# A change to a kernel

A Trainium2 kernel in raw Bass. Each change is traced through the code before it is run; then its result is given, and at the end why.

## The inputs

From the reference program:

~~~python
kernel_name = 'mk_vit_tower_d1_tok_img768_r4_f95233'
~~~

The reference program's inputs, by name, type and shape:

~~~text
x: float32 [64, 3, 96, 96]
L0_tok_proj_w: float32 [192, 768]
L0_tok_proj_b: float32 [192]
L0_tok_cls_token: float32 [1, 1, 192]
L0_tok_pos_embedding: float32 [1, 37, 192]
L0_attn_W_lin: float32 [576, 192]
L0_attn_b_lin: float32 [576]
L0_attn_conv_w: float32 [576, 1, 3]
L0_attn_conv_b: float32 [576]
L0_attn_W_out: float32 [192, 192]
L0_attn_b_out: float32 [192]
L0_attn_h_param: float32 [2, 192, 512]
L0_attn_win_b: float32 [1, 192, 1]
L0_attn_alphas: float32 [1, 192, 1]
L0_attn_Bmat: float32 [2, 1, 192, 1]
L0_ffn_weights_in: float32 [21, 192]
L0_ffn_weights_out: float32 [21, 192]
~~~

## The kernel

This version passes the check below.

~~~python
from contextlib import ExitStack
import numpy as np
import concourse.bass as bass
from concourse import mybir
F32 = mybir.dt.float32
ALU = mybir.AluOpType
ACT = mybir.ActivationFunctionType
AX_X = mybir.AxisListType.X
IMAGES = 64
CHANNELS_IN, SIDE, PATCH = 3, 96, 16
PATCHES = (SIDE // PATCH) ** 2
SEQ = PATCHES + 1
POS = 40
TILE_IMAGES = 3
ROWS = TILE_IMAGES * POS
TILES = -(-IMAGES // TILE_IMAGES)
SLOTS = TILES * TILE_IMAGES
D = 192
KDIM = CHANNELS_IN * PATCH * PATCH
KCH = KDIM // 128
GROUPS = 3
DG = D // GROUPS
ORDERS = 2
ZC = (ORDERS + 1) * D
ZCH = [(c, min(128, ZC - c)) for c in range(0, ZC, 128)]
EPS = 1e-5
MAXLEN = 512
NODES = 21
TREE = 31
BATCH = 4
USLOTS = 3 * BATCH
STEPS = [list(range(t, min(t + BATCH, TILES))) for t in range(0, TILES, BATCH)]
SPARE_STEPS = [3, 5]
PITCH = 2 * POS
STRIP = (DG - 1) * PITCH + POS
BLK = 8
NBLK = DG // BLK
LATE = 3
HALVES = [sum(STEPS[:LATE], []), sum(STEPS[LATE:], [])]
def build(nc, xT, wproj, posb, wlinA, wlinB, convw, woutA, woutB, filt, fpar, lags, ident, wffi, wffo, out):
    ctx = ExitStack()
    with ctx:
        def sb(name, shape):
            return ctx.enter_context(nc.sbuf_tensor(name, shape, F32))
        def sem(name):
            return ctx.enter_context(nc.semaphore(name))
        bank = [ctx.enter_context(nc.psum_tensor(f"bank{i}", [128, 512], F32)) for i in range(8)]
        ident_sb = sb("ident_sb", [128, 128])
        wproj_sb = sb("wproj_sb", [128, KCH, D])
        pos_sb = sb("pos_sb", [ROWS, D])
        wlinA_sb = sb("wlinA_sb", [128, ZC])
        wlinB_sb = sb("wlinB_sb", [128, ZC])
        convw_sb = sb("convw_sb", [128, len(ZCH), 4])
        woutA_sb = sb("woutA_sb", [128, D])
        woutB_sb = sb("woutB_sb", [128, D])
        wffi_sb = sb("wffi_sb", [128, 2, NODES])
        wffo_sb = sb("wffo_sb", [128, D])
        neghalf = sb("neghalf", [ROWS, BATCH])
        xbuf = sb("xbuf", [128, BATCH, KCH * ROWS])
        h = sb("h", [ROWS, TILES, D])
        u = sb("u", [ROWS, USLOTS, D])
        stats = sb("stats", [ROWS, 2, 6])
        mv = sb("mv", [ROWS, TILES, 2])
        vareps = sb("vareps", [ROWS, BATCH])
        rstd = sb("rstd", [ROWS, TILES])
        uTA = sb("uTA", [128, 2, BATCH * ROWS])
        uTB = sb("uTB", [128, 2, BATCH * ROWS])
        zc = sb("zc", [128, 2, len(ZCH), BATCH * ROWS])
        nmax = sb("nmax", [ROWS, TILES, ORDERS])
        esum = sb("esum", [ROWS, TILES, ORDERS])
        rsum = sb("rsum", [ROWS, TILES, ORDERS])
        stage = sb("stage", [ROWS, BATCH, GROUPS, ORDERS + 1, DG])
        posb_sb = stage[:, 0].rearrange("p g a d -> p (g a d)")[:, 0:2 * D].rearrange("p (a d) -> p a d", a=2)
        X3 = sb("X3", [ROWS, SLOTS, ORDERS + 1, DG])
        filt_sb = sb("filt_sb", [128, 2, ORDERS, 2 * POS])
        fpar_sb = sb("fpar_sb", [128, 2, 4])
        lags_sb = sb("lags_sb", [128, POS])
        env = sb("env", [128, 2, POS])
        fabs = sb("fabs", [128, 2, ORDERS, POS])
        rnorm = sb("rnorm", [128, ORDERS, POS])
        ones_sb = sb("ones_sb", [128, 128])
        scratch = nc.dram_tensor("filter_rows", [ORDERS, D + 1, PITCH], F32, kind="Internal").ap()
        toep0_sb = sb("toep0_sb", [128, DG * ROWS])
        toep = [toep0_sb[0:ROWS, :].rearrange("p (a b) -> p a b", b=ROWS), sb("toep1_sb", [ROWS, DG, ROWS])]
        late_slots = SLOTS - -(-STRIP // ((ORDERS + 1) * DG))
        strip = [toep[1][:, :, :].rearrange("p a b -> p (a b)")[:, 0:STRIP],
                 X3[:, late_slots:, :, :].rearrange("p b a d -> p (b a d)")[:, 0:STRIP]]
        xflat = xbuf[:, :, :].rearrange("p a b -> p (a b)")
        AHEAD = DG * ROWS // (KCH * ROWS)
        def images(t):
            if t < BATCH:
                return xbuf[:, t, :]
            if t < BATCH + AHEAD:
                return toep0_sb[:, (t - BATCH) * KCH * ROWS:(t - BATCH + 1) * KCH * ROWS]
            return xbuf[:, (t - AHEAD) % BATCH, :]
        def images_free(queue, t):
            if t >= BATCH + AHEAD:
                before = t - AHEAD - BATCH if t < AHEAD + 2 * BATCH else t - BATCH
                queue.wait_ge(tok_ready, before + 1)
        zflat = zc[:, 0].rearrange("p a b -> p (a b)")
        ytmp = [zflat[0:ROWS, k * 512:(k + 1) * 512].rearrange("p (b d) -> p b d", d=BLK) for k in range(2)]
        spare = xflat[0:ROWS, 4 * ROWS:4 * ROWS + BATCH * (ORDERS + 1) * D].rearrange(
            "p (t g a d) -> p t g a d", t=BATCH, g=GROUPS, a=ORDERS + 1)
        vTA = [xflat[:, k * ROWS:(k + 1) * ROWS] for k in range(2)]
        vTB = [xflat[:, (2 + k) * ROWS:(3 + k) * ROWS] for k in range(2)]
        n2TA, n2TB = uTA, uTB
        tflat = toep0_sb[0:ROWS, :]
        used = [0]
        def part(n):
            used[0] += n
            return tflat[:, used[0] - n:used[0]]
        act_ = [part(len(ts) * NODES).rearrange("p (t n) -> p t n", n=NODES) for ts in HALVES]
        sgn = [part(len(ts) * 15).rearrange("p (t n) -> p t n", n=15) for ts in HALVES]
        reach = [part(len(ts) * (TREE + 1)).rearrange("p (t n) -> p t n", n=TREE + 1) for ts in HALVES]
        coef = [part(len(ts) * (TREE + 1)).rearrange("p (t n) -> p t n", n=TREE + 1) for ts in HALVES]
        q = [part(len(ts) * 8).rearrange("p (t n) -> p t n", n=8) for ts in HALVES]
        last = [part(len(ts) * 6).rearrange("p (t n) -> p t n", n=6) for ts in HALVES]
        sums = [part(len(ts) * 2).rearrange("p (t n) -> p t n", n=2) for ts in HALVES]
        coefT = sb("coefT", [128, 2, BATCH * ROWS])
        warm = coefT[:, :, :].rearrange("p a b -> p (a b)")
        WARM_START, WARM_MOVE = 2, (3, 3, 4, 2)
        warm_ready = sem("warm_ready")
        w_first = [sem(f"w_first{k}") for k in range(2)]
        w_pos = sem("w_pos")
        w_rest = sem("w_rest")
        w_late = sem("w_late")
        w_filt = sem("w_filt")
        x_in = [sem(f"x_in{t}") for t in range(TILES)]
        const_ready = sem("const_ready")
        ones_ready = sem("ones_ready")
        pos_ready = sem("pos_ready")
        tok_ready = sem("tok_ready")
        h_ready = sem("h_ready")
        st_ready = sem("st_ready")
        mv_ready = sem("mv_ready")
        ve_ready = sem("ve_ready")
        rstd_ready = sem("rstd_ready")
        u_ready = sem("u_ready")
        uT_ready = sem("uT_ready")
        uT_copied = sem("uT_copied")
        z_ready = sem("z_ready")
        tap2_ready = sem("tap2_ready")
        tap1_ready = sem("tap1_ready")
        zc_ready = sem("zc_ready")
        xs_ready = sem("xs_ready")
        v_ready = sem("v_ready")
        max_ready = sem("max_ready")
        exp_ready = sem("exp_ready")
        rsum_ready = sem("rsum_ready")
        gate_ready = sem("gate_ready")
        gate_last = sem("gate_last")
        vtok_ready = sem("vtok_ready")
        moved = [sem(f"moved{k}") for k in range(4)]
        moved_pool = sem("moved_pool")
        moved_act = sem("moved_act")
        env_exp = sem("env_exp")
        filt_step = sem("filt_step")
        norm_all = sem("norm_all")
        filt_saved = sem("filt_saved")
        toep_made = sem("toep_made")
        toep_in = [sem(f"toep_in{i}") for i in range(ORDERS)]
        y_ready = sem("y_ready")
        gated = sem("gated")
        v_added = sem("v_added")
        wout_ready = sem("wout_ready")
        vT_ready = sem("vT_ready")
        vT_copied = sem("vT_copied")
        o_ready = sem("o_ready")
        h2_ready = sem("h2_ready")
        st2_ready = sem("st2_ready")
        mv2_ready = sem("mv2_ready")
        ve2_ready = sem("ve2_ready")
        rstd2_ready = sem("rstd2_ready")
        n2_ready = sem("n2_ready")
        n2T_ready = sem("n2T_ready")
        n2T_copied = sem("n2T_copied")
        logit_ready = sem("logit_ready")
        gelu_ready = sem("gelu_ready")
        tree = sem("tree")
        coef_ready = sem("coef_ready")
        cT_ready = sem("cT_ready")
        cT_copied = sem("cT_copied")
        ffn_ready = sem("ffn_ready")
        f_copied = sem("f_copied")
        out_early = sem("out_early")
        out_ready = sem("out_ready")
        stored = sem("stored")
        BACK = {1: [0], 2: [1], 3: [2, 3]}
        BLOCKS_AT = {(2 + n // 3, n % 3 * 2): [n] for n in range(ORDERS * GROUPS)}
        def back(g, c):
            return [STEPS[g][k] for k in BACK.get(c, []) if 0 <= g and k < len(STEPS[g])]
        def at(g, k):
            return STEPS[g][k:k + 1] if 0 <= g < len(STEPS) and k >= 0 else []
        def pairs_of(g):
            return list(range(STEPS[g][0] // 2, STEPS[g][-1] // 2 + 1))
        def turned_in(g, c):
            return pairs_of(g)[c - 2:c - 1] if g < len(STEPS) and c >= 2 else []
        def turned_behind(t):
            p = (t - BATCH - 3) // BATCH * 2 + (t - BATCH - 3) % BATCH
            return [p] if t >= BATCH + 3 and (t - BATCH - 3) % BATCH < 2 else []
        def logits_behind(t):
            return [t // BATCH - 2] if t >= 2 * BATCH and t % BATCH == 1 else []
        PAIRS = [[ts[k], ts[k + 1]] for ts in STEPS for k in range(0, len(ts), 2)]
        def staged(t):
            return (spare if t // BATCH in SPARE_STEPS else stage)[:, t % BATCH:]
        def slot_free(queue, t):
            step = t // BATCH
            if step == SPARE_STEPS[0]:
                queue.wait_ge(tok_ready, TILES)
            elif step:
                p = (t - BATCH * (2 if step > SPARE_STEPS[0] else 1)) // 2
                queue.wait_ge(moved[p % 4], 16 * len(PARTS) * (p // 4 + 1))
        def strips(queue, i):
            queue.wait_ge(filt_saved, 16 * 3)
            for g in range(GROUPS):
                src = bass.AP(scratch.tensor, (i * (D + 1) + g * DG + 1) * PITCH - (POS - SEQ), [[1, POS], [1, STRIP]])
                queue.dma_start(strip[i][g * POS:(g + 1) * POS, :], src).then_inc(toep_in[i], 16)
        EARLY = LATE * BATCH // 2
        f_sb = [toep[1][:, :, :].rearrange("p a b -> p (a b)")[:, k * 2 * D:(k + 1) * 2 * D] for k in range(EARLY)]
        def f_rows(p):
            return h[:, 2 * p:2 * p + 2].rearrange("p t d -> p (t d)")
        def added(queue, p):
            if p < EARLY:
                queue.wait_ge(out_early, p + 1)
            else:
                queue.wait_ge(out_ready, p - EARLY + 1)
        PARTS = [(j, g) for j in range(TILE_IMAGES) for g in range(GROUPS)]
        POOL_PARTS = {len(PAIRS) - 3: 3, len(PAIRS) - 2: 3, len(PAIRS) - 1: 3}
        ACT_PARTS = {len(PAIRS) - 2: 3, len(PAIRS) - 1: 3}
        SP_PARTS = {p: len(PARTS) - POOL_PARTS.get(p, 0) - ACT_PARTS.get(p, 0) for p in range(len(PAIRS))}
        DVE_SCALES = STEPS[-2][0]
        def move(queue, p, parts, signal):
            if 2 * p < DVE_SCALES:
                queue.wait_ge(gate_ready, 2 * p + 2)
            else:
                queue.wait_ge(gate_last, 2 * p + 2 - DVE_SCALES)
            queue.wait_ge(vtok_ready, 2 * p + 2)
            t0 = 2 * p
            if TILE_IMAGES * (t0 + 2) > late_slots:
                queue.wait_ge(toep_made, ORDERS * GROUPS)
            for j, g in parts:
                queue.dma_start(
                    X3[g * POS:(g + 1) * POS, TILE_IMAGES * t0 + j:TILE_IMAGES * (t0 + 1) + j + 1:TILE_IMAGES]
                    .rearrange("p b a d -> p b (a d)"),
                    staged(t0)[j * POS:(j + 1) * POS, 0:2, g].rearrange("p t a d -> p t (a d)"),
                ).then_inc(signal, 16)
        def f_bank(p):
            return bank[(3, 0, 1, 4)[p % 4]]
        def cT_bank(g):
            return bank[5 if g % 2 else 7]
        THREE = len(ZCH) * (len(STEPS) - 2)
        def z_bank(n):
            return bank[4 + n % 2] if n < THREE else bank[(0, 4, 5)[(n - THREE) % 3]]
        def v_bank(t):
            return bank[1 if t % 2 else 7]
        def xs_bank(t):
            return bank[3 if t % 2 else 6]
        def tok_bank(t):
            return bank[t % 2 if t < 2 * BATCH else 0]
        def y_block(n):
            return bank[[0, 1, 4, 5][n % 4]][0:ROWS, :].rearrange("p (b d) -> p b d", d=BLK)
        block = ctx.enter_context(nc.Block())
        @block.sync
        def _(sp):
            sp.dma_start(wproj_sb[:, 0:KCH // 2, :], wproj[:, 0:KCH // 2]).then_inc(w_first[0], 16)
            def load(t):
                sp.dma_start(images(t), xT[t]).then_inc(x_in[t], 16)
            load(0)
            sp.dma_start(wproj_sb[:, KCH // 2:, :], wproj[:, KCH // 2:]).then_inc(w_first[1], 16)
            sp.dma_start(posb_sb, posb).then_inc(w_pos, 16)
            for t in STEPS[0][1:]:
                load(t)
            for dst, src in ((ident_sb[:, :], ident), (wlinA_sb[:, :], wlinA), (wlinB_sb[:, :], wlinB),
                             (convw_sb[:, :, :], convw)):
                sp.dma_start(dst, src).then_inc(w_rest, 16)
            for t in range(BATCH, BATCH + AHEAD):
                load(t)
            for dst, src in ((woutA_sb[:, :], woutA), (woutB_sb[:, :], woutB),
                             (wffi_sb[:, :, :], wffi), (wffo_sb[:, :], wffo)):
                sp.dma_start(dst, src).then_inc(w_late, 16)
            sp.wait_ge(filt_step, 9)
            rows = scratch.rearrange("i r l -> r i l")
            sp.dma_start(rows[1:129], filt_sb[:, 0]).then_inc(filt_saved, 16)
            sp.dma_start(rows[129:D + 1], filt_sb[0:64, 1]).then_inc(filt_saved, 16)
            sp.dma_start(rows[0:1], filt_sb[127:128, 1]).then_inc(filt_saved, 16)
            for i in range(ORDERS):
                strips(sp, i)
            for p in range(len(PAIRS)):
                move(sp, p, PARTS[:SP_PARTS[p]], moved[p % 4])
            for p in range(len(PAIRS)):
                added(sp, p)
                sp.dma_start(out[:, 2 * p:2 * p + 2, :], h[:, 2 * p:2 * p + 2, :]).then_inc(stored, 16)
            sp.wait_ge(stored, 16 * len(PAIRS))
        @block.gpsimd
        def _(pool):
            for dst, src in ((filt_sb[:, :, :, :], filt), (fpar_sb[:, :, :], fpar), (lags_sb[:, :], lags)):
                pool.dma_start(dst, src).then_inc(w_filt, 16)
            nc.gpsimd.memset(neghalf[:, :], -0.5).then_inc(const_ready, 1)
            nc.gpsimd.memset(zc[:, :, :, :], 0.0).then_inc(const_ready, 1)
            nc.gpsimd.memset(ones_sb[:, :], 1.0).then_inc(const_ready, 1)
            def rsqrt(g, mv_sem, ve_sem, out_sem):
                ts = STEPS[g]
                pool.wait_ge(mv_sem, ts[-1] + 1)
                nc.gpsimd.tensor_scalar(vareps[:, 0:len(ts)], mv[:, ts[0]:ts[-1] + 1, 1], EPS, None,
                                        ALU.add).then_inc(ve_sem, 1)
                pool.wait_ge(ve_sem, g + 1)
                nc.gpsimd.tensor_tensor(rstd[:, ts[0]:ts[-1] + 1], vareps[:, 0:len(ts)], neghalf[:, 0:len(ts)],
                                        ALU.pow).then_inc(out_sem, 1)
            pool.wait_ge(const_ready, 3)
            rsqrt(0, mv_ready, ve_ready, rstd_ready)
            rsqrt(1, mv_ready, ve_ready, rstd_ready)
            rsqrt(2, mv_ready, ve_ready, rstd_ready)
            def softmax_scale(t):
                pool.wait_ge(exp_ready, 2 * t + 2)
                pool.wait_ge(rsum_ready, t + 1)
                for i in range(ORDERS):
                    s = staged(t)[:, 0, :, i, :]
                    ins = nc.gpsimd.tensor_scalar(s, s, rsum[:, t, i:i + 1], None, ALU.mult)
                ins.then_inc(gate_ready, 1)
            for g in range(len(STEPS)):
                if STEPS[g][0] < DVE_SCALES:
                    for t in STEPS[g]:
                        if g + 3 < len(STEPS) and t == STEPS[g][len(STEPS[g + 3]) - 1]:
                            rsqrt(g + 3, mv_ready, ve_ready, rstd_ready)
                        softmax_scale(t)
            for p, n in POOL_PARTS.items():
                move(pool, p, PARTS[len(PARTS) - n:], moved_pool)
            for g in range(len(STEPS)):
                rsqrt(g, mv2_ready, ve2_ready, rstd2_ready)
            for p in range(EARLY):
                pool.wait_ge(f_copied, p + 1)
                nc.gpsimd.tensor_tensor(f_rows(p), f_rows(p), f_sb[p], ALU.add).then_inc(out_early, 1)
        @block.scalar
        def _(act):
            def evac_T(src, pair, ready, copied, dstA, dstB):
                act.wait_ge(ready, pair + 1)
                half, c = 2 * pair // BATCH % 2, (2 * pair % BATCH) * ROWS
                nc.scalar.copy(dstA[:, half, c:c + 2 * ROWS], src[0:128, 0:2 * ROWS]).then_inc(copied, 1)
                nc.scalar.copy(dstB[0:64, half, c:c + 2 * ROWS], src[0:64, 2 * ROWS:4 * ROWS]).then_inc(copied, 1)
            act.wait_ge(w_filt, 16 * 3)
            for c in range(2):
                nc.scalar.activation(env[:, c], lags_sb[:, :], ACT.Exp, scale=fpar_sb[:, c, 0:1]).then_inc(env_exp, 1)
            act.wait_ge(w_rest, 16 * 4)
            act.wait_ge(const_ready, 3)
            def last_tap(g, c):
                n = len(ZCH) * g + c
                m, imgs = ZCH[c][1], len(STEPS[g]) * TILE_IMAGES
                act.wait_ge(z_ready, n + 1)
                if g >= 2 and c == 0:
                    act.wait_ge(v_ready, STEPS[g - 1][0])
                dst = zc[0:m, g % 2, c, 0:imgs * POS].rearrange("p (b l) -> p b l", l=POS)[:, :, 0:SEQ]
                src = z_bank(n)[0:m, 0:imgs * SEQ].rearrange("p (b l) -> p b l", l=SEQ)
                nc.scalar.activation(dst, src, ACT.Identity, bias=convw_sb[0:m, c, 3:4],
                                     scale=convw_sb[0:m, c, 2:3]).then_inc(tap2_ready, 1)
            def blocks(n):
                i, g = divmod(n, GROUPS)
                act.wait_ge(toep_in[i], 16 * GROUPS)
                if i:
                    act.wait_ge(toep_made, GROUPS)
                else:
                    act.wait_ge(tok_ready, BATCH + AHEAD)
                src = bass.AP(strip[i].tensor, strip[i].offset + POS - 1,
                              [list(strip[i].ap[0]), [PITCH, DG], [-1, POS]])
                nc.scalar.activation(toep[i][:, :, g * POS:(g + 1) * POS], src, ACT.Identity,
                                     scale=lags_sb[0:ROWS, SEQ + g:SEQ + g + 1]).then_inc(toep_made, 1)
            def exponentials(t):
                act.wait_ge(max_ready, t + 1)
                slot_free(act, t)
                for i in range(ORDERS):
                    nc.scalar.activation(
                        staged(t)[:, 0, :, i, :],
                        xs_bank(t)[0:ROWS, i * D:(i + 1) * D].rearrange("p (g d) -> p g d", g=GROUPS),
                        ACT.Exp, bias=nmax[:, t, i:i + 1], accum_out=esum[:, t, i:i + 1]).then_inc(exp_ready, 1)
            def u_evac(p):
                evac_T(bank[2], p, uT_ready, uT_copied, uTA, uTB)
            def load(t):
                images_free(act, t)
                act.dma_start(images(t), xT[t]).then_inc(x_in[t], 16)
            for t in range(BATCH + AHEAD, AHEAD + 2 * BATCH):
                load(t)
            for p in pairs_of(0):
                u_evac(p)
            for g in range(len(STEPS) + 1):
                for c in range(len(ZCH)):
                    if g < len(STEPS):
                        last_tap(g, c)
                    for p in turned_in(g + 1, c):
                        u_evac(p)
                    for n in BLOCKS_AT.get((g, c), []):
                        blocks(n)
                    for t in back(g - 1, c - 1 if len(STEPS) - 2 <= g < len(STEPS) else c):
                        exponentials(t)
                    for t in at(g + 3, c - 1):
                        if t >= AHEAD + 2 * BATCH:
                            load(t)
            for p, n in ACT_PARTS.items():
                move(act, p, PARTS[SP_PARTS[p]:SP_PARTS[p] + n], moved_act)
            def vT_evac(t):
                act.wait_ge(vT_ready, t + 1)
                if t >= 2:
                    act.wait_ge(o_ready, t - 1)
                src = bank[t % 2][0:64, 0:3 * ROWS].rearrange("p (j g l) -> p g j l", g=GROUPS, j=TILE_IMAGES)
                for g, dst in enumerate((vTA[t % 2][0:64], vTA[t % 2][64:128], vTB[t % 2][0:64])):
                    nc.scalar.copy(dst.rearrange("p (j l) -> p j l", j=TILE_IMAGES), src[:, g]).then_inc(vT_copied, 1)
            def n2_evac(p):
                evac_T(bank[2], p, n2T_ready, n2T_copied, n2TA, n2TB)
            def gelu(k):
                act.wait_ge(logit_ready, k + 1)
                n = len(HALVES[k])
                logits = bank[3 if k == 0 else 6][0:ROWS, 0:n * NODES].rearrange("p (t n) -> p t n", n=NODES)
                nc.scalar.activation(act_[k], logits, ACT.Gelu).then_inc(gelu_ready, 1)
            def c_evac(g):
                act.wait_ge(cT_ready, g + 1)
                if g >= 2:
                    act.wait_ge(ffn_ready, 2 * (g - 1))
                n = len(STEPS[g]) * ROWS
                nc.scalar.copy(coefT[0:NODES, g % 2, 0:n], cT_bank(g)[0:NODES, 0:n]).then_inc(cT_copied, 1)
            for t in range(TILES):
                vT_evac(t)
                for p in turned_behind(t):
                    n2_evac(p)
                if LATE - 1 in logits_behind(t):
                    gelu(0)
            for p in range(sum(len(turned_behind(t)) for t in range(TILES)), len(PAIRS)):
                n2_evac(p)
            gelu(1)
            c_evac(0)
            for g in range(LATE):
                if g + 1 < LATE:
                    c_evac(g + 1)
                for p in pairs_of(g):
                    act.wait_ge(ffn_ready, p + 1)
                    nc.scalar.copy(f_sb[p], f_bank(p)[0:ROWS, 0:2 * D]).then_inc(f_copied, 1)
            for g in range(LATE, len(STEPS)):
                c_evac(g)
        @block.vector
        def _(dve):
            def tt(o, a, b, op):
                return nc.vector.tensor_tensor(o, a, b, op)
            nc.vector.memset(warm, 0.0).then_inc(warm_ready, 1)
            nc.vector.memset(uTB[64:128, :, :], 0.0).then_inc(ones_ready, 1)
            dve.wait_ge(ones_ready, 1)
            nc.vector.memset(uTB[64:65, :, :], 1.0).then_inc(ones_ready, 1)
            dve.wait_ge(w_pos, 16)
            tt(pos_sb[:, :], posb_sb[:, 0], posb_sb[:, 1], ALU.add).then_inc(pos_ready, 1)
            dve.wait_ge(pos_ready, 1)
            def moments(t, h_sem, st_sem, mv_sem):
                dve.wait_ge(h_sem, t + 1)
                nc.vector.bn_stats(stats[:, t % 2], h[:, t]).then_inc(st_sem, 1)
                dve.wait_ge(st_sem, t + 1)
                nc.vector.bn_aggr(mv[:, t], stats[:, t % 2]).then_inc(mv_sem, 1)
            def embed(t):
                dve.wait_ge(tok_ready, t + 1)
                tt(h[:, t], tok_bank(t)[0:ROWS, 0:D], pos_sb[:, :], ALU.add).then_inc(h_ready, 1)
                moments(t, h_ready, st_ready, mv_ready)
            def normalise(ts, rstd_sem, out_sem):
                for t in ts:
                    dve.wait_ge(rstd_sem, t // BATCH + 1)
                    nc.vector.tensor_scalar(u[:, t % USLOTS], h[:, t], mv[:, t, 0:1], rstd[:, t:t + 1],
                                            ALU.subtract, ALU.mult).then_inc(out_sem, 1)
            def first_taps(g, c):
                n = len(ZCH) * g + c
                m, imgs = ZCH[c][1], len(STEPS[g]) * TILE_IMAGES
                dst = zc[0:m, g % 2, c, 0:imgs * POS].rearrange("p (b l) -> p b l", l=POS)
                src = z_bank(n)[0:m, 0:imgs * SEQ].rearrange("p (b l) -> p b l", l=SEQ)
                dve.wait_ge(tap2_ready, n + 1)
                nc.vector.scalar_tensor_tensor(dst[:, :, 1:SEQ], src[:, :, 0:SEQ - 1], convw_sb[0:m, c, 1:2],
                                               dst[:, :, 1:SEQ], ALU.mult, ALU.add).then_inc(tap1_ready, 1)
                dve.wait_ge(tap1_ready, n + 1)
                nc.vector.scalar_tensor_tensor(dst[:, :, 2:SEQ], src[:, :, 0:SEQ - 2], convw_sb[0:m, c, 0:1],
                                               dst[:, :, 2:SEQ], ALU.mult, ALU.add).then_inc(zc_ready, 1)
            def maxima_and_v(t):
                dve.wait_ge(xs_ready, t + 1)
                nc.vector.tensor_reduce(nmax[:, t, :], xs_bank(t)[0:ROWS, 0:2 * D].rearrange("p (a d) -> p a d", a=2),
                                        AX_X, ALU.max, negate=True).then_inc(max_ready, 1)
                dve.wait_ge(v_ready, t + 1)
                slot_free(dve, t)
                tt(staged(t)[:, 0, :, ORDERS, :], v_bank(t)[0:ROWS, 0:D].rearrange("p (g d) -> p g d", g=GROUPS),
                   u[:, t % USLOTS].rearrange("p (g d) -> p g d", g=GROUPS), ALU.add).then_inc(vtok_ready, 1)
            def inverse_sums(t):
                dve.wait_ge(exp_ready, 2 * t + 2)
                nc.vector.reciprocal(rsum[:, t, :], esum[:, t, :]).then_inc(rsum_ready, 1)
            f = filt_sb[:, :, :, 0:SEQ]
            done = [0]
            def step(*made):
                for ins in made:
                    ins.then_inc(filt_step, 1)
                    done[0] += 1
                dve.wait_ge(filt_step, done[0])
            def filters_windowed():
                fa = fabs[:, :, :, 0:SEQ]
                dve.wait_ge(w_filt, 16 * 3)
                dve.wait_ge(env_exp, 2)
                step(*(nc.vector.scalar_tensor_tensor(
                    f[:, c], env[:, c, 0:SEQ].unsqueeze(1).broadcast_to([128, ORDERS, SEQ]), fpar_sb[:, c, 1:2],
                    f[:, c], ALU.add, ALU.mult) for c in range(2)))
                step(nc.vector.tensor_scalar(fa.rearrange("p c i l -> p (c i) l"),
                                             f.rearrange("p c i l -> p (c i) l"), -1.0, None, ALU.mult))
                step(tt(fa.rearrange("p c i l -> p (c i) l"), fa.rearrange("p c i l -> p (c i) l"),
                        f.rearrange("p c i l -> p (c i) l"), ALU.max))
            def filters_normed():
                dve.wait_ge(norm_all, 1)
                sums_ = bank[3][0:128, 0:ORDERS * SEQ].rearrange("p (i l) -> p i l", i=ORDERS)
                step(nc.vector.reciprocal(rnorm[:, :, 0:SEQ], sums_))
                step(*(tt(f[:, c], f[:, c], rnorm[:, :, 0:SEQ], ALU.mult) for c in range(2)))
                step(*(tt(f[:, c, :, SEQ - 1:SEQ], f[:, c, :, SEQ - 1:SEQ], fpar_sb[:, c, 2:4].unsqueeze(2), ALU.add) for c in range(2)))
            for t in STEPS[0]:
                embed(t)
            filters_windowed()
            normalise(STEPS[0], rstd_ready, u_ready)
            for t in STEPS[1][:2]:
                embed(t)
            filters_normed()
            for t in STEPS[1][2:]:
                embed(t)
            for g in range(len(STEPS) + 1):
                for c in range(len(ZCH)):
                    if g < len(STEPS):
                        first_taps(g, c)
                    for t in at(g + 1, 2 * c - 2) + at(g + 1, 2 * c - 1) if c else []:
                        if t >= USLOTS:
                            dve.wait_ge(vtok_ready, t - USLOTS + 1)
                        normalise([t], rstd_ready, u_ready)
                    for t in back(g - 1, c - 1):
                        inverse_sums(t)
                        if t >= DVE_SCALES:
                            dve.wait_ge(rsum_ready, t + 1)
                            for i in range(ORDERS):
                                e = staged(t)[:, 0, :, i, :]
                                ins = nc.vector.tensor_scalar(e, e, rsum[:, t, i:i + 1], None, ALU.mult)
                            ins.then_inc(gate_last, 1)
                    for t in back(g - 1, c):
                        maxima_and_v(t)
                    for t in at(g + 2, c):
                        embed(t)
            dve.wait_ge(w_late, 16 * 4)
            tt(woutA_sb[:, 0:128], woutA_sb[:, 0:128], ident_sb[:, :], ALU.add).then_inc(wout_ready, 1)
            tt(woutB_sb[0:64, 128:D], woutB_sb[0:64, 128:D], ident_sb[0:64, 0:64], ALU.add).then_inc(wout_ready, 1)
            for k in range(2):
                nc.vector.memset(vTB[k][64:128, :], 0.0).then_inc(wout_ready, 1)
            dve.wait_ge(wout_ready, 4)
            for k in range(2):
                nc.vector.memset(vTB[k][64:65, :], 1.0).then_inc(wout_ready, 1)
            n = 0
            for i in range(ORDERS):
                for k in range(NBLK):
                    dve.wait_ge(y_ready, n + 1)
                    gate = X3[:, 0:IMAGES, i, k * BLK:(k + 1) * BLK]
                    v = X3[:, 0:IMAGES, ORDERS, k * BLK:(k + 1) * BLK]
                    y = y_block(n)
                    tt(ytmp[n % 2], y, gate, ALU.mult).then_inc(gated, 1)
                    dve.wait_ge(gated, n + 1)
                    tt(v, v, ytmp[n % 2], ALU.add).then_inc(v_added, 1)
                    n += 1
            def residual(ts):
                for t in ts:
                    dve.wait_ge(o_ready, t + 1)
                    tt(h[:, t], bank[4 + t % 2][0:ROWS, 0:D], h[:, t], ALU.add).then_inc(h2_ready, 1)
                    moments(t, h2_ready, st2_ready, mv2_ready)
            steps = [0]
            FIRST_WALK = LATE * BATCH + BATCH + 2
            def link(ins):
                ins.then_inc(tree, 1)
                steps[0] += 1
                dve.wait_ge(tree, steps[0])
            def walk(k, part):
                ts = HALVES[k]
                a, s, r, c, qq = act_[k], sgn[k], reach[k], coef[k], q[k]
                nl = NODES - 1
                if part == 0:
                    dve.wait_ge(gelu_ready, k + 1)
                    logits = bank[3 if k == 0 else 6][0:ROWS, 0:len(ts) * NODES].rearrange("p (t n) -> p t n", n=NODES)
                    link(nc.vector.tensor_scalar(s, logits[:, :, 0:15], 0.0, None, ALU.is_gt))
                    nc.vector.tensor_copy(r[:, :, 2:3], s[:, :, 0:1])
                    nc.vector.tensor_scalar(r[:, :, 1:2], s[:, :, 0:1], -1.0, 1.0, ALU.mult, ALU.add)
                    link(tt(c[:, :, 2:3], a[:, :, 0:1], s[:, :, 0:1], ALU.mult))
                    link(tt(c[:, :, 1:2], a[:, :, 0:1], c[:, :, 2:3], ALU.subtract))
                elif part < 4:
                    lo, hi = 2 ** part - 1, 2 ** (part + 1) - 1
                    w = hi - lo
                    right = slice(2 * lo + 2, 2 * hi + 1, 2)
                    left = slice(2 * lo + 1, 2 * hi, 2)
                    tt(r[:, :, right], r[:, :, lo:hi], s[:, :, lo:hi], ALU.mult)
                    link(tt(qq[:, :, 0:w], r[:, :, lo:hi], a[:, :, lo:hi], ALU.mult))
                    tt(r[:, :, left], r[:, :, lo:hi], r[:, :, right], ALU.subtract)
                    link(tt(c[:, :, right], qq[:, :, 0:w], s[:, :, lo:hi], ALU.mult))
                    link(tt(c[:, :, left], qq[:, :, 0:w], c[:, :, right], ALU.subtract))
                elif part == 4:
                    nc.vector.tensor_reduce(sums[k][:, :, 0:1], c[:, :, nl:TREE], AX_X, ALU.add)
                    link(nc.vector.tensor_reduce(sums[k][:, :, 1:2], r[:, :, nl:TREE], AX_X, ALU.add))
                    link(nc.vector.tensor_copy(r[:, :, nl:nl + 1], sums[k][:, :, 1:2]))
                    link(tt(last[k], r[:, :, 15:NODES], a[:, :, 15:NODES], ALU.mult))
                else:
                    link(nc.vector.tensor_reduce(sums[k][:, :, 1:2], last[k], AX_X, ALU.add))
                    link(tt(sums[k][:, :, 0:1], sums[k][:, :, 0:1], sums[k][:, :, 1:2], ALU.add))
                    link(nc.vector.scalar_tensor_tensor(c[:, :, nl:nl + 1], a[:, :, nl:nl + 1], 5.0,
                                                        sums[k][:, :, 0:1], ALU.mult, ALU.add))
                    nc.vector.memset(c[:, :, 0:1], 0.0).then_inc(coef_ready, 1)
            for t in range(TILES):
                residual([t])
                if t and t % BATCH == 0:
                    g = t // BATCH - 1
                    if g >= 3:
                        dve.wait_ge(n2T_ready, STEPS[g - 3][-1] // 2 + 1)
                    normalise(STEPS[g], rstd2_ready, n2_ready)
                if t >= FIRST_WALK:
                    walk(0, t - FIRST_WALK)
            normalise(STEPS[-1], rstd2_ready, n2_ready)
            for part in range(TILES - FIRST_WALK, 6):
                walk(0, part)
            for part in range(6):
                walk(1, part)
            for p in range(EARLY, len(PAIRS)):
                dve.wait_ge(ffn_ready, p + 1)
                tt(f_rows(p), f_bank(p)[0:ROWS, 0:2 * D], f_rows(p), ALU.add).then_inc(out_ready, 1)
        @block.tensor
        def _(pe):
            mm = nc.tensor.matmul
            def warm_up(n, width=512, into=2):
                for _ in range(n):
                    mm(bank[into][:, 0:width], warm[:, 0:128], warm[:, 0:width], start=True, stop=True)
            pe.wait_ge(warm_ready, 1)
            warm_up(WARM_START)
            def embed(t):
                pe.wait_ge(x_in[t], 16)
                if t >= 2 * BATCH:
                    pe.wait_ge(h_ready, t)
                elif t >= 2:
                    pe.wait_ge(h_ready, t - 1)
                for c in range(KCH):
                    if t == 0 and c == KCH // 2:
                        pe.wait_ge(w_first[1], 16)
                    ins = mm(tok_bank(t)[0:ROWS, 0:D], images(t)[:, c * ROWS:(c + 1) * ROWS],
                             wproj_sb[:, c, :], start=(c == 0), stop=(c == KCH - 1))
                ins.then_inc(tok_ready, 1)
            def turn(p, src_sem, ready, copied):
                pe.wait_ge(src_sem, 2 * p + 2)
                if p:
                    pe.wait_ge(copied, 2 * p)
                for k in range(2):
                    s = u[:, (2 * p + k) % USLOTS, :]
                    nc.tensor.transpose(bank[2][0:128, k * ROWS:(k + 1) * ROWS], s[:, 0:128], ident_sb[0:ROWS, 0:ROWS])
                for k in range(2):
                    s = u[:, (2 * p + k) % USLOTS, :]
                    ins = nc.tensor.transpose(bank[2][0:64, (2 + k) * ROWS:(3 + k) * ROWS], s[:, 128:D],
                                              ident_sb[0:ROWS, 0:ROWS])
                ins.then_inc(ready, 1)
            def in_project(g, c):
                n = len(ZCH) * g + c
                (c0, m), imgs = ZCH[c], len(STEPS[g]) * TILE_IMAGES
                pe.wait_ge(uT_copied, STEPS[g][-1] + 1)
                if n == THREE:
                    pe.wait_ge(h_ready, TILES)
                elif n >= 2:
                    pe.wait_ge(zc_ready, n - 2 if n > THREE else n - 1)
                dst = z_bank(n)[0:m, 0:imgs * SEQ].rearrange("p (b l) -> p b l", l=SEQ)
                for w, src, rows, a in ((wlinA_sb, uTA, 128, True), (wlinB_sb, uTB, 128, False)):
                    rhs = src[0:rows, g % 2, 0:imgs * POS].rearrange("p (b l) -> p b l", l=POS)[:, :, 0:SEQ]
                    ins = mm(dst, w[0:rows, c0:c0 + m], rhs, start=a, stop=not a)
                ins.then_inc(z_ready, 1)
            def turn_back(t):
                g = t // BATCH
                pe.wait_ge(zc_ready, len(ZCH) * (g + 1))
                if t >= 2:
                    pe.wait_ge(exp_ready, 2 * (t - 1))
                    pe.wait_ge(vtok_ready, t - 1)
                cols = slice((t % BATCH) * ROWS, (t % BATCH + 1) * ROWS)
                for c in range(3):
                    ins = nc.tensor.transpose(xs_bank(t)[0:ROWS, c * 128:(c + 1) * 128],
                                              zc[:, g % 2, c, cols], ident_sb[:, :])
                ins.then_inc(xs_ready, 1)
                nc.tensor.transpose(v_bank(t)[0:ROWS, 0:128], zc[:, g % 2, 3, cols], ident_sb[:, :])
                nc.tensor.transpose(v_bank(t)[0:ROWS, 128:D], zc[0:64, g % 2, 4, cols],
                                    ident_sb[0:64, 0:64]).then_inc(v_ready, 1)
            pe.wait_ge(w_first[0], 16)
            for t in STEPS[0]:
                embed(t)
            embed(STEPS[1][0])
            pe.wait_ge(filt_step, 4)
            pe.wait_ge(const_ready, 3)
            for c in range(2):
                ins = mm(bank[3][0:128, 0:ORDERS * SEQ].rearrange("p (i l) -> p i l", i=ORDERS), ones_sb[:, :],
                         fabs[:, c, :, 0:SEQ], start=(c == 0), stop=(c == 1))
            ins.then_inc(norm_all, 1)
            for t in STEPS[1][1:]:
                embed(t)
            pe.wait_ge(w_rest, 16 * 4)
            pe.wait_ge(ones_ready, 2)
            for p in range(2):
                turn(p, u_ready, uT_ready, uT_copied)
            for g in range(len(STEPS) + 1):
                for c in range(len(ZCH)):
                    if g < len(STEPS):
                        in_project(g, c)
                    for p in turned_in(g + 1, c):
                        turn(p, u_ready, uT_ready, uT_copied)
                    for t in back(g - 1, c):
                        turn_back(t)
                    for t in at(g + 2, c):
                        embed(t)
            warm_up(WARM_MOVE[0])
            for k in range(2):
                pe.wait_ge(gate_last, TILES - DVE_SCALES - 1 + k)
                warm_up(WARM_MOVE[k + 1])
            for k in (3, 0, 1, 2):
                if k == (len(PAIRS) - 1) % 4:
                    warm_up(WARM_MOVE[3])
                pe.wait_ge(moved[k], 16 * sum(SP_PARTS[p] for p in range(k, len(PAIRS), 4)))
            pe.wait_ge(moved_pool, 16 * sum(POOL_PARTS.values()))
            pe.wait_ge(moved_act, 16 * sum(ACT_PARTS.values()))
            n = 0
            for i in range(ORDERS):
                pe.wait_ge(toep_made, GROUPS * (i + 1))
                for k in range(NBLK):
                    if n >= 4:
                        pe.wait_ge(gated, n - 3)
                    if i:
                        pe.wait_ge(v_added, k + 1)
                    for j in range(BLK):
                        d, wide = k * BLK + j, min(2, BLK - j)
                        ins = mm(y_block(n)[:, :, j:j + wide], toep[i][:, d, :],
                                 X3[:, 0:IMAGES, ORDERS, d:d + wide], start=True, stop=True)
                    ins.then_inc(y_ready, 1)
                    n += 1
            warm_up(1)
            pe.wait_ge(v_added, n)
            pe.wait_ge(wout_ready, 6)
            def v_turn(t):
                if t >= 2:
                    pe.wait_ge(vT_copied, 3 * (t - 1))
                for j in range(TILE_IMAGES):
                    ins = nc.tensor.transpose(bank[t % 2][0:64, j * ROWS:(j + 1) * ROWS],
                                              X3[:, TILE_IMAGES * t + j, ORDERS, :], ident_sb[0:ROWS, 0:ROWS])
                ins.then_inc(vT_ready, 1)
            def project(t):
                pe.wait_ge(vT_copied, 3 * (t + 1))
                if t >= 2:
                    pe.wait_ge(h2_ready, t - 1)
                mm(bank[4 + t % 2][0:ROWS, 0:D], vTA[t % 2], woutA_sb[:, :], start=True, stop=False)
                mm(bank[4 + t % 2][0:ROWS, 0:D], vTB[t % 2], woutB_sb[:, :], start=False, stop=True).then_inc(o_ready, 1)
            def logits(g):
                pe.wait_ge(n2T_copied, STEPS[g][-1] + 1)
                half = 0 if g < LATE else 1
                for t in STEPS[g]:
                    o = (t - HALVES[half][0]) * NODES
                    dst = bank[3 if half == 0 else 6][0:ROWS, o:o + NODES]
                    c = (t % BATCH) * ROWS
                    mm(dst, n2TA[:, g % 2, c:c + ROWS], wffi_sb[:, 0, :], start=True, stop=False)
                    ins = mm(dst, n2TB[:, g % 2, c:c + ROWS], wffi_sb[:, 1, :], start=False, stop=True)
                if g in (LATE - 1, len(STEPS) - 1):
                    ins.then_inc(logit_ready, 1)
            def c_turn(g):
                half = 0 if g < LATE else 1
                pe.wait_ge(coef_ready, half + 1)
                if g >= 2:
                    pe.wait_ge(cT_copied, g - 1)
                for k, t in enumerate(STEPS[g]):
                    ins = nc.tensor.transpose(cT_bank(g)[0:NODES, k * ROWS:(k + 1) * ROWS],
                                              coef[half][:, t - HALVES[half][0], 0:NODES], ident_sb[0:ROWS, 0:ROWS])
                ins.then_inc(cT_ready, 1)
            def tree_out(g):
                pe.wait_ge(cT_copied, g + 1)
                for k, p in enumerate(pairs_of(g)):
                    if p >= 4:
                        if p - 4 < EARLY:
                            pe.wait_ge(f_copied, p - 3)
                        else:
                            pe.wait_ge(out_ready, p - 3 - EARLY)
                    for m in range(2):
                        ins = mm(f_bank(p)[0:ROWS, m * D:(m + 1) * D],
                                 coefT[:, g % 2, (2 * k + m) * ROWS:(2 * k + m + 1) * ROWS],
                                 wffo_sb[:, :], start=True, stop=True)
                    ins.then_inc(ffn_ready, 1)
            turned = 0
            for t in range(TILES):
                v_turn(t)
                if t:
                    project(t - 1)
                if t == TILES - 1:
                    project(t)
                for p in turned_behind(t):
                    turn(p, n2_ready, n2T_ready, n2T_copied)
                    turned += 1
                for g in logits_behind(t):
                    logits(g)
            for g in range(TILES // BATCH - 1, len(STEPS)):
                for p in pairs_of(g):
                    if p >= turned:
                        warm_up(1, 256, into=7)
                        turn(p, n2_ready, n2T_ready, n2T_copied)
                warm_up(1, 256, into=7)
                logits(g)
            for lot in (range(LATE), range(LATE, len(STEPS))):
                c_turn(lot[0])
                for g in lot:
                    if g + 1 in lot:
                        c_turn(g + 1)
                    tree_out(g)
_SHAPE_OUT = [ROWS, TILES, D]
def _laid_out(i):
    a = {k: np.asarray(v) for k, v in i.items()}
    side = SIDE // PATCH
    f = np.float32
    p = a["x"].reshape(IMAGES, CHANNELS_IN, side, PATCH, side, PATCH).transpose(0, 2, 4, 1, 3, 5)
    x = np.zeros((SLOTS, POS, KDIM), f)
    x[:IMAGES, 1:SEQ] = p.reshape(IMAGES, PATCHES, KDIM)
    xT = x.reshape(TILES, ROWS, KCH, 128).transpose(0, 3, 2, 1).reshape(TILES, 128, KCH * ROWS)
    wproj = a["L0_tok_proj_w"].T.reshape(KCH, 128, D).transpose(1, 0, 2)
    posb = np.zeros((TILE_IMAGES, POS, 2, D), f)
    posb[:, :SEQ, 0] = a["L0_tok_pos_embedding"][0]
    posb[:, 0, 1] = a["L0_tok_cls_token"][0, 0]
    posb[:, 1:SEQ, 1] = a["L0_tok_proj_b"]
    wl = a["L0_attn_W_lin"].T
    wlinB = np.zeros((128, ZC), f)
    wlinB[:64], wlinB[64] = wl[128:], a["L0_attn_b_lin"]
    cw = np.zeros((len(ZCH) * 128, 4), f)
    cw[:ZC, 0:3], cw[:ZC, 3] = a["L0_attn_conv_w"][:, 0], a["L0_attn_conv_b"]
    convw = cw.reshape(len(ZCH), 128, 4).transpose(1, 0, 2)
    wo = a["L0_attn_W_out"].T
    woutB = np.zeros((128, D), f)
    woutB[:64], woutB[64] = wo[128:], a["L0_attn_b_out"]
    filt = np.zeros((2 * 128, ORDERS, 2 * POS), f)
    filt[:D, :, 0:SEQ] = a["L0_attn_h_param"][:, :, :SEQ].transpose(1, 0, 2)[:, :, ::-1]
    fpar = np.zeros((2 * 128, 4), f)
    fpar[:D, 0], fpar[:D, 1] = a["L0_attn_alphas"].reshape(D), a["L0_attn_win_b"].reshape(D)
    fpar[:D, 2:4] = a["L0_attn_Bmat"].reshape(ORDERS, D).T
    lags = np.zeros((128, POS), f)
    lags[:, :SEQ] = (np.arange(SEQ, dtype=f) / f(MAXLEN - 1)).astype(f)[::-1]
    lags[:ROWS, SEQ:] = np.arange(ROWS)[:, None] // POS == np.arange(GROUPS)
    wi = np.zeros((256, NODES), f)
    wi[:D] = a["L0_ffn_weights_in"].T
    wffi = wi.reshape(2, 128, NODES).transpose(1, 0, 2)
    return dict(xT=xT, wproj=wproj, posb=posb.reshape(ROWS, 2, D), wlinA=wl[:128], wlinB=wlinB, convw=convw,
                woutA=wo[:128], woutB=woutB,
                filt=filt.reshape(2, 128, ORDERS, 2 * POS).transpose(1, 0, 2, 3),
                fpar=fpar.reshape(2, 128, 4).transpose(1, 0, 2), lags=lags, ident=np.eye(128, dtype=f), wffi=wffi,
                wffo=np.concatenate([a["L0_ffn_weights_out"], np.zeros((128 - NODES, D), f)]))
def kernel(**inputs):
    import concourse.bacc as bacc
    from concourse.bass_utils import run_bass_kernel_spmd
    nc = bacc.Bacc("TRN2", target_bir_lowering=False, num_devices=1)
    arrays, args = {}, []
    for name, a in _laid_out(inputs).items():
        a = np.ascontiguousarray(a)
        arrays[f"in_{name}"] = a
        args.append(nc.dram_tensor(f"in_{name}", a.shape, F32, kind="ExternalInput").ap())
    out = nc.dram_tensor("out_rows", _SHAPE_OUT, F32, kind="ExternalOutput").ap()
    build(nc, *args, out)
    r = run_bass_kernel_spmd(nc, [arrays], core_ids=[0])
    rows = r.results[0]["out_rows"].reshape(TILE_IMAGES, POS, TILES, D).transpose(2, 0, 1, 3)
    return rows.reshape(SLOTS, POS, D)[:IMAGES, :SEQ]
~~~

## The check

Each version is built for the chip and then run in the instruction-level simulator with its race detector on. The run must end, and the outputs must be finite and agree with the reference within bounds. A version can fail by a data race, a semaphore race, a deadlock, NaN or inf, wrong values, a read of memory that it has not written, or a refusal by the build. The simulator fills memory that was never written with NaN and refuses most reads of bytes that still belong to an earlier tile.

## Change 1, to the kernel above

~~~diff
--- before.py
+++ after.py
@@ -80,6 +80,7 @@
         rnorm = sb("rnorm", [128, ORDERS, POS])
         ones_sb = sb("ones_sb", [128, 128])
         scratch = nc.dram_tensor("filter_rows", [ORDERS, D + 1, PITCH], F32, kind="Internal").ap()
+        tokens = nc.dram_tensor("token_rows", [SLOTS * POS, GROUPS * (ORDERS + 1) * DG], F32, kind="Internal").ap()
         toep0_sb = sb("toep0_sb", [128, DG * ROWS])
         toep = [toep0_sb[0:ROWS, :].rearrange("p (a b) -> p a b", b=ROWS), sb("toep1_sb", [ROWS, DG, ROWS])]
         late_slots = SLOTS - -(-STRIP // ((ORDERS + 1) * DG))
@@ -118,7 +119,7 @@
         sums = [part(len(ts) * 2).rearrange("p (t n) -> p t n", n=2) for ts in HALVES]
         coefT = sb("coefT", [128, 2, BATCH * ROWS])
         warm = coefT[:, :, :].rearrange("p a b -> p (a b)")
-        WARM_START, WARM_MOVE = 2, (3, 3, 4, 2)
+        WARM_START, WARM_MOVE = 2, (2, 2, 2, 1)
         warm_ready = sem("warm_ready")
         w_first = [sem(f"w_first{k}") for k in range(2)]
         w_pos = sem("w_pos")
@@ -150,7 +151,9 @@
         gate_ready = sem("gate_ready")
         gate_last = sem("gate_last")
         vtok_ready = sem("vtok_ready")
-        moved = [sem(f"moved{k}") for k in range(4)]
+        written = [sem(f"written{p}") for p in range(TILES // 2)]
+        moved = sem("moved")
+        moved_last = sem("moved_last")
         moved_pool = sem("moved_pool")
         moved_act = sem("moved_act")
         env_exp = sem("env_exp")
@@ -186,7 +189,7 @@
         out_ready = sem("out_ready")
         stored = sem("stored")
         BACK = {1: [0], 2: [1], 3: [2, 3]}
-        BLOCKS_AT = {(2 + n // 3, n % 3 * 2): [n] for n in range(ORDERS * GROUPS)}
+        BLOCKS_AT = {(1, 1): [0], (2, 0): [1], (2, 1): [2], (3, 0): [3], (3, 1): [4], (4, 0): [5]}
         def back(g, c):
             return [STEPS[g][k] for k in BACK.get(c, []) if 0 <= g and k < len(STEPS[g])]
         def at(g, k):
@@ -209,7 +212,7 @@
                 queue.wait_ge(tok_ready, TILES)
             elif step:
                 p = (t - BATCH * (2 if step > SPARE_STEPS[0] else 1)) // 2
-                queue.wait_ge(moved[p % 4], 16 * len(PARTS) * (p // 4 + 1))
+                queue.wait_ge(written[p], 16)
         def strips(queue, i):
             queue.wait_ge(filt_saved, 16 * 3)
             for g in range(GROUPS):
@@ -225,19 +228,34 @@
             else:
                 queue.wait_ge(out_ready, p - EARLY + 1)
         PARTS = [(j, g) for j in range(TILE_IMAGES) for g in range(GROUPS)]
-        POOL_PARTS = {len(PAIRS) - 3: 3, len(PAIRS) - 2: 3, len(PAIRS) - 1: 3}
-        ACT_PARTS = {len(PAIRS) - 2: 3, len(PAIRS) - 1: 3}
-        SP_PARTS = {p: len(PARTS) - POOL_PARTS.get(p, 0) - ACT_PARTS.get(p, 0) for p in range(len(PAIRS))}
+        LAST = len(PAIRS) - 1
+        SP_LAST, ACT_LAST, POOL_LAST = PARTS[:2], PARTS[2:6], PARTS[6:]
         DVE_SCALES = STEPS[-2][0]
-        def move(queue, p, parts, signal):
+        def staged_both(queue, p):
             if 2 * p < DVE_SCALES:
                 queue.wait_ge(gate_ready, 2 * p + 2)
             else:
                 queue.wait_ge(gate_last, 2 * p + 2 - DVE_SCALES)
             queue.wait_ge(vtok_ready, 2 * p + 2)
-            t0 = 2 * p
-            if TILE_IMAGES * (t0 + 2) > late_slots:
+        ROW = GROUPS * (ORDERS + 1) * DG
+        def write_rows(queue, p):
+            staged_both(queue, p)
+            dst = bass.AP(tokens.tensor, 2 * p * ROWS * ROW, [[ROW, ROWS], [ROWS * ROW, 2], [1, ROW]])
+            queue.dma_start(dst, staged(2 * p)[:, 0:2].rearrange("p t g a d -> p t (g a d)")).then_inc(written[p], 16)
+        def read_rows(queue, p):
+            queue.wait_ge(written[p], 16)
+            s0, n = 2 * p * TILE_IMAGES, 2 * TILE_IMAGES
+            if s0 + n > late_slots:
                 queue.wait_ge(toep_made, ORDERS * GROUPS)
+            for g in range(GROUPS):
+                src = bass.AP(tokens.tensor, s0 * POS * ROW + g * (ORDERS + 1) * DG,
+                              [[ROW, POS], [POS * ROW, n], [1, (ORDERS + 1) * DG]])
+                queue.dma_start(X3[g * POS:(g + 1) * POS, s0:s0 + n].rearrange("p b a d -> p b (a d)"),
+                                src).then_inc(moved, 16)
+        def move_last(queue, parts, signal):
+            staged_both(queue, LAST)
+            queue.wait_ge(toep_made, ORDERS * GROUPS)
+            t0 = 2 * LAST
             for j, g in parts:
                 queue.dma_start(
                     X3[g * POS:(g + 1) * POS, TILE_IMAGES * t0 + j:TILE_IMAGES * (t0 + 1) + j + 1:TILE_IMAGES]
@@ -285,8 +303,10 @@
             sp.dma_start(rows[0:1], filt_sb[127:128, 1]).then_inc(filt_saved, 16)
             for i in range(ORDERS):
                 strips(sp, i)
-            for p in range(len(PAIRS)):
-                move(sp, p, PARTS[:SP_PARTS[p]], moved[p % 4])
+            for p in range(LAST):
+                write_rows(sp, p)
+                read_rows(sp, p)
+            move_last(sp, SP_LAST, moved_last)
             for p in range(len(PAIRS)):
                 added(sp, p)
                 sp.dma_start(out[:, 2 * p:2 * p + 2, :], h[:, 2 * p:2 * p + 2, :]).then_inc(stored, 16)
@@ -323,8 +343,7 @@
                         if g + 3 < len(STEPS) and t == STEPS[g][len(STEPS[g + 3]) - 1]:
                             rsqrt(g + 3, mv_ready, ve_ready, rstd_ready)
                         softmax_scale(t)
-            for p, n in POOL_PARTS.items():
-                move(pool, p, PARTS[len(PARTS) - n:], moved_pool)
+            move_last(pool, POOL_LAST, moved_pool)
             for g in range(len(STEPS)):
                 rsqrt(g, mv2_ready, ve2_ready, rstd2_ready)
             for p in range(EARLY):
@@ -393,8 +412,7 @@
                     for t in at(g + 3, c - 1):
                         if t >= AHEAD + 2 * BATCH:
                             load(t)
-            for p, n in ACT_PARTS.items():
-                move(act, p, PARTS[SP_PARTS[p]:SP_PARTS[p] + n], moved_act)
+            move_last(act, ACT_LAST, moved_act)
             def vT_evac(t):
                 act.wait_ge(vT_ready, t + 1)
                 if t >= 2:
@@ -702,12 +720,11 @@
             for k in range(2):
                 pe.wait_ge(gate_last, TILES - DVE_SCALES - 1 + k)
                 warm_up(WARM_MOVE[k + 1])
-            for k in (3, 0, 1, 2):
-                if k == (len(PAIRS) - 1) % 4:
-                    warm_up(WARM_MOVE[3])
-                pe.wait_ge(moved[k], 16 * sum(SP_PARTS[p] for p in range(k, len(PAIRS), 4)))
-            pe.wait_ge(moved_pool, 16 * sum(POOL_PARTS.values()))
-            pe.wait_ge(moved_act, 16 * sum(ACT_PARTS.values()))
+            pe.wait_ge(moved, 16 * GROUPS * LAST)
+            warm_up(WARM_MOVE[3])
+            pe.wait_ge(moved_last, 16 * len(SP_LAST))
+            pe.wait_ge(moved_pool, 16 * len(POOL_LAST))
+            pe.wait_ge(moved_act, 16 * len(ACT_LAST))
             n = 0
             for i in range(ORDERS):
                 pe.wait_ge(toep_made, GROUPS * (i + 1))
~~~

### Trace

1. Hunks in order.
- New DRAM tensor `tokens`, shape [2640, 576].
- `WARM_MOVE` becomes (2, 2, 2, 1).
- Semaphores: list `moved[4]` goes; `written[0..10]`, one `moved` and one `moved_last` arrive.
- `BLOCKS_AT` places blocks 0..5 at (1,1), (2,0), (2,1), (3,0), (3,1), (4,0).
- `slot_free` waits on `written[p]`.
- `move` and its PARTS tables are replaced by `staged_both`, `write_rows`, `read_rows`, `move_last`.
- SP runs write and read for pairs 0..9 and then 2 parts of pair 10.
- Pool issues 3 parts and ACT 4 parts of pair 10.
- PE waits on the new totals.

2. Constants: TILES 22, SLOTS 66, ROWS 120, POS 40, 11 pairs, LAST 10, ROW 576, DVE_SCALES 16. STEPS are 0-3, 4-7, 8-11, 12-15, 16-19, 20-21. STRIP is 63*80+40 = 5080, which takes 27 slots of 192, so `late_slots` is 39. AHEAD is 7680//720 = 10.

3. Does `write_rows` put each value where `read_rows` looks? The destination is offset 2p*120*576 with [[576,120],[69120,2],[1,576]]. Partition r = j*40+l of tile t lands in row t*120+j*40+l, which is (3t+j)*40+l, or slot*40+l. The source `staged(2 * p)[:, 0:2]` as [120,2,576] has the free order g, a, d. The read starts at 6p*40*576 + g*192 with [[576,40],[23040,6],[1,192]], so partition l, slot 6p+b, 192 values of group g. It goes to `X3[g * POS:(g + 1) * POS, s0:s0 + n]` as [40,6,192]. For p=0 the slots are 0..5, for p=5 they are 30..35, for p=9 they are 54..59. Shapes and indices agree, and the last row written is 2399 of 2640.

4. Are the operands legal? The SBUF partition comes from dim 0 in both DMAs, and later dims stay within the row, as the Trainium skill's DMA page requires. `bass.AP(tokens.tensor, ...)` is built as the strips build theirs from `scratch.tensor`. The last dim is contiguous, 2304 or 768 bytes. No cast and no transpose occurs.

5. Can the read of DRAM see stale or unwritten rows? Queue order alone would not help. `read_rows` opens with `queue.wait_ge(written[p], 16)`, and only one DMA increments `written[p]`, so 16 means everything landed. That is the completion rule of the Trainium skill's DMA page. No row is written twice.

6. Is the staged data complete before `write_rows`? For p=0 it waits `gate_ready` 2 and `vtok_ready` 2; p=7 waits `gate_ready` 16, which is all of Pool's tiles 0..15. For p=8 it waits `gate_last` 2, for p=9 `gate_last` 4, with `vtok_ready` 18 and 20. The scaling that increments follows `exp_ready` 2t+2, so exponentials are in too.

7. Does `slot_free` name the right former tenant? Stage hosts steps 0, 1, 2, 4; spare hosts 3 and 5. t=4 gives p=0, t=7 gives p=1, t=8 gives p=2, t=11 gives p=3. t=16 gives (16-8)//2 = 4 and t=19 gives 5, the pairs of step 2. t=20 gives 6, tiles 12 and 13 in spare. t=12 still waits `tok_ready` 22, since spare overlays the image buffers. The sole reader of each reused slot is the DMA that `written[p]` counts.

8. Strip and X3 share bytes: strip[1] is X3 slots 39..65. Could an early read overwrite it? p=5 ends at slot 36, below 39. p=6 covers 36..41, and 42 > 39 triggers `wait_ge(toep_made, ORDERS * GROUPS)`. `move_last` takes the same wait on all three queues. The strip load itself precedes these through `toep_in[1]` and blocks 3..5. Closed.

9. Does block 0 at (1,1) overwrite images 4..13 in `toep0_sb`? `blocks` waits `tok_ready` 14, which is after embed(13). But can that wait now deadlock, being earlier than before? PE issues embed(13) at (1,1), after in_project(1,1) and turn_back(0). in_project(1,1) has n=6 and needs `zc_ready` 5, DVE's step 0 work. turn_back(0) needs `zc_ready` 5 as well. embed(13) needs `h_ready` 13, DVE's embed(12) at (1,0); DVE reaches it after first_taps(1,0), fed by ACT's last_tap(1,0), already issued. PE's embed(12) needs `h_ready` 12, DVE's (0,3). in_project(1,0) needs `uT_copied` 8, from u_evac at ACT's (0,2) and (0,3). Image 13 comes from SP without a wait. Nothing in the chain sits behind block 0 on ACT.

10. `toep_in[0]` needs SP's strips, which need `filt_saved` 48 and `filt_step` 9. DVE finishes the filters before its main loop, fed by PE's `norm_all`. Block 3 at (3,0) overwrites strip[0] inside toep[1]; it waits `toep_made` 3, reached when blocks 0..2 finish by (2,1). No cycle.

11. Could the late block 5 at (4,0) lock up with SP? SP stalls at read_rows(6) until `toep_made` 6. To reach (4,0), ACT must issue exponentials 8..11 at g=3, which need `written[2]` and `written[3]`. Those come from pairs 4..7 scaled after g=2, and SP meets them before pair 6. last_tap(4,0) needs `v_ready` 12, tiles 0..11. write_rows(6) needs tiles 12 and 13, processed at g=4 and so past block 5 in any case. Later, exponentials 16..19 need `written[4]` and `written[5]`, already issued; tile 20 needs `written[6]`, which SP issues before the stall. Closed.

12. Totals. SP makes 10 pairs times 3 reads, 480 on `moved`, and PE waits 16*3*10 = 480. Parts 2, 4, 3 give 32, 64, 48 on `moved_last`, `moved_act`, `moved_pool`, and the slices [:2], [2:6], [6:] cover all nine (j, g). Each PE wait is for the full total, so no subset of increments can meet it. In `move_last`, t0=20, slots 60+j and 63+j, reaching 65. With reads through 59, all 66 slots are filled before any y matmul.

13. Removed waits: did an old `moved[k]` order something else? DVE's gate work on X3 follows `y_ready`, behind PE's waits. The vTA and vTB columns 0..479 lie below spare, which starts at 480. ACT and Pool go on after issuing their parts and write neither stage nor spare. No old name (`POOL_PARTS`, `SP_PARTS`, `moved[`) remains in use.

14. The `WARM_MOVE` warm-up matmuls write bank 2. Its last evacuation precedes in_project(5, ·), which waits `uT_copied` 22. Indices 0..3 of `WARM_MOVE` are all used, and the smaller counts change only time. Semaphores grow by a net 9 to somewhat over a hundred, below the 256 on the core, of which some are reserved. SBUF does not grow.

15. Weighing: no suspicion stayed open. The riskiest new access is the read back of `tokens` into X3, closed by `queue.wait_ge(written[p], 16)`, with the strip overlap closed by the `toep_made` wait from p=6 on. The earlier block 0 is the next risk, closed by the embed(13) chain of step 9. The forecast is that this version passes.

Verdict before the run: it passes the check (chance of passing: 93 in 100).

### Result

The version passed the check. It also gave the right result on a Trainium2 chip.

## Why change 1 passed

A near version failed with a semaphore race:

~~~text
SemaphoreRace: PE (I-2138) waits for semaphore $164 moved >= 480, which can be met by SP (I-93) (incremented it to 16), SP (I-94) (incremented it to 32), SP (I-95) (incremented it to 48), SP (I-100) (incremented it to 64), SP (I-101) (incremented it to 80), SP (I-102) (incremented it to 96), SP (I-107) (incremented it to 112), SP (I-108) (incremented it to 128), SP (I-109) (incremented it to 144), SP (I-114) (incremented it to 160), SP (I-115) (incremented it to 176), SP (I-116) (incremented it to 192), SP (I-121) (incremented it to 208), SP (I-122) (incremented it to 224), SP (I-123) (incremented it to 240), SP (I-128) (incremented it to 256), SP (I-129) (incremented it to 272), SP (I-130)  [cut]
~~~

From that version to this one:

~~~diff
--- before.py
+++ after.py
@@ -154,4 +154,5 @@
         written = [sem(f"written{p}") for p in range(TILES // 2)]
         moved = sem("moved")
+        moved_last = sem("moved_last")
         moved_pool = sem("moved_pool")
         moved_act = sem("moved_act")
@@ -306,5 +307,5 @@
                 write_rows(sp, p)
                 read_rows(sp, p)
-            move_last(sp, SP_LAST, moved)
+            move_last(sp, SP_LAST, moved_last)
             for p in range(len(PAIRS)):
                 added(sp, p)
@@ -722,5 +723,5 @@
             pe.wait_ge(moved, 16 * GROUPS * LAST)
             warm_up(WARM_MOVE[3])
-            pe.wait_ge(moved, 16 * (GROUPS * LAST + len(SP_LAST)))
+            pe.wait_ge(moved_last, 16 * len(SP_LAST))
             pe.wait_ge(moved_pool, 16 * len(POOL_LAST))
             pe.wait_ge(moved_act, 16 * len(ACT_LAST))
~~~

The place most easily broken is the PE wait on the SP reads. SP issues 10 pairs times 3 `read_rows` DMAs on `moved`, 480 in all, and then two parts of the last pair. In this version those two use `moved_last`, so `pe.wait_ge(moved, 16 * GROUPS * LAST)` asks for everything `moved` can ever receive. It cannot pass until all 30 reads have landed.

In the near version `move_last(sp, SP_LAST, moved)` put 32 more on the same semaphore, total 512. The wait for 480 then stood in the middle of the count. The message names exactly that wait, `moved >= 480`, and lists the SP increments that can meet it. Its list is cut, so that the two last-pair DMAs are among them is likely, from the code. Their increments could stand in for those of an unfinished read.

The DMA skill page supports the rule: SDMA engines finish independently, completion is not FIFO per issuing engine, and DMAs in flight on one semaphore can fill each other's count. The later near wait for 512 was a full total; the message printed does not name it. The separate semaphore leaves `moved_last` with its own full total, `16 * len(SP_LAST)` = 32.

The trace in hindsight. The forecast was right. Step 12 decided it: 480, 32, 64 and 48 are each the whole of their semaphore, "so no subset of increments can meet it".

Step 11 is false at "Those come from pairs 4..7": `written[2]` and `written[3]` belong to pairs 2 and 3, tiles 4..7. Its conclusion holds, since SP meets both before pair 6.

Step 7 is false at "The sole reader of each reused slot is the DMA": the scaling `tensor_scalar` also reads it in place, but `staged_both` waits for `gate_ready` or `gate_last` before that DMA.

The pass settles for the checker the doubts of steps 9 and 11 about early block 0 and late block 5. No step rested on left-out lines. The net 9 semaphores of step 14 recount correctly. Step 15, not step 14, ranks the risks, and it does not list the wait on `moved` that broke the near version.

To carry over. When several DMAs in flight are gathered on one semaphore, compare each wait with the total of all increments that can be in flight at it; a wait for less than that total needs the later DMAs on another semaphore, or held back until it passes or until the DMAs it counts have completed.
